# A change to a kernel

A Trainium2 kernel in raw Bass. Each change is traced through the code before it is run; then its result is given, and at the end why.

## The inputs

From the reference program:

~~~python
kernel_name = 'mk_adj_preln_d2_adj_r2_5cc257'
~~~

The reference program's inputs, by name, type and shape:

~~~text
x: float32 [128, 128, 384]
adj: float32 [128, 128, 128]
L0_gnn_Wq: float32 [384, 384]
L0_gnn_bq: float32 [384]
L0_gnn_Wk: float32 [384, 384]
L0_gnn_bk: float32 [384]
L0_gnn_Wv: float32 [384, 384]
L0_gnn_bv: float32 [384]
L0_gnn_beta: float32 []
L1_gnn_Wq: float32 [384, 384]
L1_gnn_Wk: float32 [384, 384]
L1_gnn_Wv: float32 [384, 384]
L1_gnn_bv: float32 [384]
L1_gnn_Wo: float32 [384, 384]
L1_gnn_bo: float32 [384]
~~~

## The kernel

This version passes the check below. Parts that the changes do not touch are left out, as marked.

~~~python
from contextlib import ExitStack
from itertools import count
import concourse.bass as bass
from concourse import mybir
F32 = mybir.dt.float32
F16 = mybir.dt.float16
ALU = mybir.AluOpType
ACT = mybir.ActivationFunctionType
AX = mybir.AxisListType
GRAPHS, NODES, DIM, HEADS = 128, 128, 384, 12
HEAD = DIM // HEADS
P = 128
KC = DIM // P
HC = P // HEAD
GROUP = 4
# ... lines 16 to 29 left out
SCALE = (float(HEAD) ** -0.5, float(DIM) ** -0.5)
# ... lines 31 to 33 left out
     (7, 7, 0), (4, 1, 0), (8, 3, 2), (0, 1, 12)),
    ((0, 6, 0), (2, 6, 0), (0, 7, 1), (7, 0, 5), (0, 4, 0), (9, 1, 6), (2, 2, 0), (1, 0, 2),
     (2, 7, 4), (0, 0, 2), (4, 0, 0), (7, 0, 3)),
)
PROJ_FIRST = ((0, 0, 0),) * 4 + ((4, 4, 3),) * 6 + ((4, 4, 4),) * 2
PROJ_LAST_QK = ((0, 4, 1), (1, 4, 0), (0, 4, 1), (4, 0, 1), (0, 4, 1), (5, 0, 1), (4, 1, 1), (2, 2, 1), (4, 4, 2),
                (2, 0, 0), (0, 0, 0), (0, 0, 0))
PROJ_LAST_V = ((0, 0, 5), (0, 0, 4), (0, 0, 0)) * GROUP
HIGH_AT = ((0, 1), (0, 1), (1, 0))
LOW_AT = ((0, 2), (0, 2), (1, 2))
MATMULS = 3 * KC
NORM_SLOTS = (0, 2, 3, 5)
STATS_AT = (0, 1)
MOMENTS_AT = (1, 1)
CENTRE_AT = (1, 2)
SPLIT_AT = (2, 0)
TURN_H_AT = (3, 1)
# ... lines 51 to 68 stand in the diff
LOW_ROWS_AT = (3, 0)
LOAD_SLOTS = ({}, {}, {0: 3, 3: 4, 6: 5, 9: 6}, {})
HIGH_SLOTS = ({2: 0, 3: 1, 5: 2}, {}, {3: 3, 6: 4, 9: 5}, {0: 6})
LOW_SLOTS = ({4: 0, 6: 1, 8: 2}, {}, {4: 3, 7: 4, 10: 5}, {1: 6})
class Unit:
    def __init__(self, n, layer, group, half, parity, side, last):
        self.n, self.layer, self.group, self.half, self.parity = n, layer, group, half, parity
        self.side, self.last = side, last
FIRST_UNITS = ((0, 0), (0, 1), (0, 2), (1, 0), (1, 1))
LAST_UNITS = ((0, GROUPS - 2), (0, GROUPS - 1), (1, GROUPS - 3), (1, GROUPS - 2), (1, GROUPS - 1))
def layer_and_group(n):
    if n < len(FIRST_UNITS):
        return FIRST_UNITS[n]
    if n >= UNITS - len(LAST_UNITS):
        return LAST_UNITS[n - UNITS + len(LAST_UNITS)]
    return (0, (n + 1) // 2) if n % 2 else (1, n // 2 - 1)
def unit(n):
    layer, group = layer_and_group(n)
    return Unit(n, layer, group, n // 2, n % 2, group % 2, layer_and_group(n - 1) if n > 0 else None)
def loop_unit(i, k, off):
    if off % 2:
        group = (off + 1) // 2 + k
        return Unit(i * 2 + (2 * k + off), 0, i + group, i + (k + (off - 1) // 2), 1, (FIRST_LOOP + group) % 2,
                    (1, i + (group - 2)))
    group = off // 2 - 1 + k
    return Unit(i * 2 + (2 * k + off), 1, i + group, i + (k + off // 2), 0, (FIRST_LOOP + group) % 2,
                (0, i + (group + 1)))
class Phase:
# ... lines 97 to 101 left out
    def counts(self):
        return self.table or PROJ[self.attend.layer]
    def part(self, s, r):
        if self.project is None:
# ... lines 106 to 164 left out
def some(value):
    return not isinstance(value, int) or value > 0
# ... lines 167 to 172 left out
def finished(p, s, place, at):
    u, c = unit_of_chunk(p, s - at[0])
    if u is None or place != at[1] or c % KC != KC - 1:
        return None, 0
    return u, c // KC
def normed_in(p, s, place, at):
    if p.norm is None or place != at[1] or s - at[0] not in p.norm_slots:
# ... lines 180 to 189 left out
def of_layer(u, b, layer):
    return u is not None and u.layer == layer
def build(nc, x, adj, w0q, b0q, w0k, b0k, w0v, b0v, beta, w1q, w1k, w1v, b1v, w1o, b1o, out):
    weights = (w0q, w0k, w0v, w1q, w1k, w1v, w1o)
    w_scale = (QK0_SCALE, QK0_SCALE, W_SCALE, W_SCALE, W_SCALE, W_SCALE, W_SCALE)
    with ExitStack() as ctx:
        def sb(name, shape, dt=F32):
            return ctx.enter_context(nc.sbuf_tensor(name, shape, dt))
        def sem(name):
            return ctx.enter_context(nc.semaphore(name))
        w_hi = [sb(f"w_hi{m}", [P, KC, DIM], F16) for m in range(WEIGHTS)]
        w_lo = [sb(f"w_lo{m}", [P, KC, DIM], F16) for m in range(WEIGHTS)]
        ident = sb("ident", [P, P])
# ... lines 203 to 210 left out
        bv_rows = [sb(f"bv_rows{m}", [P, DIM]) for m in range(2)]
        bo_rows = sb("bo_rows", [P, DIM])
        x_norm = sb("x_norm", [P, GROUP, DIM])
        x_res = sb("x_res", [P, GROUP, DIM])
        x_mid = sb("x_mid", [P, GROUP, DIM])
        x_mid_bo = [sb(f"x_mid_bo{b}", [P, GROUP, DIM]) for b in range(2)]
# ... lines 217 to 223 left out
        centred = [sb(f"centred{b}", [P, DIM]) for b in range(2)]
        h_rows32 = sb("h_rows32", [P, DIM])
        h_rows = [sb(f"h_rows{b}", [P, 2, DIM], F16) for b in range(2)]
        h = [sb(f"h{b}", [P, 2, KC, TOK], F16) for b in range(2)]
        part_hi = [sb(f"part_hi{t}", [P, KC, TOK], F16) for t in range(2)]
        part_lo = [sb(f"part_lo{t}", [P, KC, TOK], F16) for t in range(2)]
        stacked = [[sb(f"stack{t}{b}", [P, KC, HC, TOK], F16) for b in range(2)] for t in range(2)]
        v32 = [sb(f"v32{b}", [P, GROUP, DIM]) for b in range(2)]
        neg = [sb(f"neg{b}", [P, HC, NODES]) for b in range(2)]
        neg_max = sb("neg_max", [P, 2, HEADS])
        pair_sum = sb("pair_sum", [P, HC, NODES // 2])
        four_sum = [sb(f"four_sum{b}", [P, HEADS, NODES // 4]) for b in range(2)]
        row_sum = sb("row_sum", [P, HEADS])
        off_zero = sb("off_zero", [P, HEADS])
        live = sb("live", [P, HEADS])
        probs = [sb(f"probs{b}", [P, HC, NODES]) for b in range(2)]
        total = sb("total", [P, 2, HEADS])
# ... lines 241 to 249 stand in the diff
        o_rows = sb("o_rows", [P, HEADS, HEAD])
        result_rows = sb("result_rows", [P, GROUP, DIM])
        def bank(name):
            return ctx.enter_context(nc.psum_tensor(name, [P, 512], F32))
        job_bank = [bank("job_bank0"), bank("job_bank1")]
# ... lines 255 to 270 stand in the diff
                return u.n * 32
            return (u.n * 2 + b // 2) * 16
        def normed_rows(u, b):
            if u.layer == 1:
                return x_mid[:, b, :]
            return x_second[:, b, :] if isinstance(u.n, int) and u.n == 1 else x_norm[:, b, :]
        consts_in = sem("consts_in")
        weight_in = [sem(f"weight_in{m}") for m in range(WEIGHTS)]
        ident_zero = sem("ident_zero")
        ident_ready = sem("ident_ready")
        half_ready = sem("half_ready")
        cols_ready = sem("cols_ready")
        w_hi_ready = sem("w_hi_ready")
        w_lo_ready = sem("w_lo_ready")
        x_first_in = [sem(f"x_first_in{b}") for b in range(GROUP)]
        x_norm_in = sem("x_norm_in")
        x_second_in = sem("x_second_in")
# ... lines 288 to 298 left out
        h_high_ready = sem("h_high_ready")
        h_rows_ready = sem("h_rows_ready")
        h_turning = sem("h_turning")
        h_in = [sem(f"h_in{b}") for b in range(2)]
        job_done = sem("job_done")
        part_hi_ready = sem("part_hi_ready")
        part_lo_ready = sem("part_lo_ready")
        stack_in = [[sem(f"stack_in{c}{b}") for b in range(2)] for c in range(KC)]
        v_ready = sem("v_ready")
        scores_done = sem("scores_done")
        neg_ready = sem("neg_ready")
        pair_sum_done = sem("pair_sum_done")
        four_sum_done = sem("four_sum_done")
        row_sum_done = sem("row_sum_done")
        off_zero_done = sem("off_zero_done")
        live_done = sem("live_done")
        exp_done = sem("exp_done")
# ... lines 316 to 326 stand in the diff
        o_hi_ready = sem("o_hi_ready")
        o_lo_ready = sem("o_lo_ready")
        out_done = sem("out_done")
        result_ready = sem("result_ready")
        x_mid_ready = sem("x_mid_ready")
        x_mid_bo_ready = sem("x_mid_bo_ready")
        stored = [sem(f"stored{b}") for b in range(GROUP)]
        def staging(m):
            if m < 3:
                whole = stacked[m % 2][m // 2][:, :, :, :].rearrange("p c h t -> p (c h t)").bitcast(F32)
                return whole[:, 0:KC * DIM].rearrange("p (c n) -> p c n", c=KC)
            return (x_mid, x_mid_bo[0], x_mid_bo[1], result_rows)[m - 3][:, 0:KC, :]
        x_second = probs_t[1][:, :, :].rearrange("p h q -> p (h q)").rearrange("p (b d) -> p b d", b=GROUP)
        x_groups = x.rearrange("(g b) n d -> g n b d", b=GROUP)
        adj_groups = adj.rearrange("(g b) q k -> g q b k", b=GROUP)
        block = ctx.enter_context(nc.Block())
        @block.sync
        def _(sp):
            def load_first(b):
                sp.dma_start(x_norm[:, b, :], x[b]).then_inc(x_first_in[b], 16)
            load_first(0)
            load_first(1)
            def load_weight(m):
                sp.dma_start(staging(m), weights[m].rearrange("(c p) n -> p c n", p=P)).then_inc(weight_in[m], 16)
# ... lines 351 to 354 left out
            sp.dma_start(b_raw[0][:, :], b0q.rearrange("(c p) -> p c", p=P),
                         allow_slow_non_contiguous=True).then_inc(consts_in, 16)
            sp.dma_start(b_raw[1][:, :], b0k.rearrange("(c p) -> p c", p=P),
                         allow_slow_non_contiguous=True).then_inc(consts_in, 16)
            sp.dma_start(beta_raw[:, :], beta[0].partition_broadcast(P)).then_inc(consts_in, 16)
            sp.dma_start(bv_rows[0][:, :], b0v.partition_broadcast(P)).then_inc(consts_in, 16)
            sp.dma_start(bv_rows[1][:, :], b1v.partition_broadcast(P)).then_inc(consts_in, 16)
            sp.dma_start(bo_rows[:, :], b1o.partition_broadcast(P)).then_inc(consts_in, 16)
            load_weight(2)
            def stack(u, j):
                t, c = j % 2, j // 2
                if j == 0 and isinstance(u.n, int) and u.n == 0:
                    sp.wait_ge(w_lo_ready, 3)
                if j == 0 and some(u.n * SLOTS - SLOTS):
                    sp.wait_ge(scores_done, u.n * SLOTS - SLOTS)
                sp.wait_ge(part_hi_ready, u.n * QK_JOBS + (j + 1))
                for r in ((0, 2), (0, 1))[t]:
                    sp.dma_start(stacked[t][u.parity][HEAD * r:HEAD * (r + 1), c, :, :],
                                 part_hi[t][:, c, :]).then_inc(stack_in[c][u.parity], 16)
                r = (1, 2)[t]
# ... lines 375 to 380 stand in the diff
                        g = p.attend.group
                        if not isinstance(g, int) or g + 1 < GROUPS:
                            sp.wait_ge(bias_ready, g + 1)
                            sp.dma_start(adj0[:, :, :], adj_groups[g + 1]).then_inc(adj0_in, 16)
                    if s == 1 and p.look is not None and p.look.layer == 1:
                        u = p.look
                        sp.wait_ge(neg_ready, u.n * SLOTS - SLOTS)
                        sp.dma_start(adj1[u.side][:, :, :], adj_groups[u.group]).then_inc(adj1_in, 16)
                    for j in p.jobs_due(LOW_AT, s, 0):
# ... lines 390 to 395 stand in the diff
                            sp.dma_start(out[u.group * GROUP + b, :, :], result_rows[:, b, :]).then_inc(stored[b], 16)
                        u, b = normed_in(p, s, place, TURN_H_AT)
                        if u is not None:
                            sp.wait_ge(h_rows_ready, u.n * GROUP + (b + 1))
                            if b == 0 and some(u.n * JOBS - JOBS):
                                sp.wait_ge(job_done, u.n * JOBS - JOBS)
                            sp.sem_inc(h_turning, 1)
                            sp.dma_start_transpose(
                                h[u.parity][:, :, :, P * b:P * (b + 1)].rearrange("p l c t -> p (l c) t"),
                                rows_of(u, b)[:, :, :].rearrange("p l d -> p (l d)")).then_inc(h_in[b % 2], 16)
                    for place in (1, 2):
                        for j in p.jobs_due(LOW_AT, s, place):
                            if j < QK_JOBS:
                                stack(p.project, j)
                    if p.tail is not None and p.tail.layer == 0 and s == (4 if p.attend.layer == 0 else 6):
                        g = p.tail.group
                        if not isinstance(g, int) or g + 1 < GROUPS:
                            sp.wait_ge(x_mid_ready, g * GROUP + GROUP)
                            sp.dma_start(x_res[:, :, :], x_groups[g + 1]).then_inc(x_res_in, 16)
                    if s == 10 and p.norm is not None and p.norm.layer == 0:
                        g = p.norm.group
                        if isinstance(g, int) and g < 2:
                            if g == 1:
                                sp.wait_ge(centred_ready, GROUP)
                                sp.dma_start(x_norm[:, :, :], x_groups[2]).then_inc(x_norm_in, 16)
                        elif not isinstance(g, int) or g < GROUPS - 1:
                            sp.wait_ge(centred_ready, p.norm.n * GROUP + GROUP)
                            sp.dma_start(x_norm[:, :, :], x_groups[g + 1]).then_inc(x_norm_in, 16)
                    if p.weights == 0 and s == 5:
                        sp.dma_start(x_second, x_groups[1]).then_inc(x_second_in, 16)
                    if p.weights is not None and s in LOAD_SLOTS[p.weights]:
                        load_weight(LOAD_SLOTS[p.weights][s])
            phase(before()[0])
            sp.dma_start(adj0[:, :, :], adj_groups[0]).then_inc(adj0_in, 16)
            phase(before()[1])
            sp.dma_start(x_res[:, :, :], x_groups[0]).then_inc(x_res_in, 16)
            run_phases(sp, phase, 2)
            for b in range(GROUP):
                sp.wait_ge(stored[b], 16 * GROUPS)
        @block.gpsimd
        def _(pool):
# ... lines 437 to 439 left out
            pool.memset(ident[:, :], 0.0).then_inc(ident_zero, 1)
            pool.memset(minus_half[:, :], -0.5).then_inc(half_ready, 1)
            pool.wait_ge(ident_zero, 1)
            pool.affine_select(out=ident[:, :], in_=ident[:, :], compare_op=ALU.not_equal, fill=1.0, base=0,
# ... lines 444 to 449 left out
            def split(u, b):
# ... lines 451 to 456 left out
                if some(n):
                    pool.wait_ge(h_rows_ready, n)
                if some(turned_before(u, b)):
                    pool.wait_ge(h_in[b % 2], turned_before(u, b))
                carry()
                pool.tensor_scalar(h_rows[b % 2][:, 0, :], centred[b % 2][:, :], rstd[:, b:b + 1], 1.0,
                                   ALU.mult, ALU.mult).then_inc(h_halves_ready, 1)
                pool.tensor_scalar(h_rows32[:, :], centred[b % 2][:, :], rstd[:, b:b + 1], 1.0,
                                   ALU.mult, ALU.mult).then_inc(h_halves_ready, 1)
                pool.wait_ge(h_halves_ready, (n - SHARED_UNITS * GROUP) * 2 + 2)
                pool.tensor_tensor(h_rows[b % 2][:, 1, :], h_rows32[:, :], h_rows[b % 2][:, 0, :],
                                   ALU.subtract).then_inc(h_rows_ready, 1)
            def sum_scores(u, c):
                n = u.group * SLOTS + (c + 1)
                b, first = c // KC, c % KC * HC
                pool.wait_ge(neg_ready, chunk(u, c))
                if some(n - 1):
                    pool.wait_ge(four_sum_done, n - 1)
                pool.tensor_tensor(pair_sum[:, :, :], neg[c % 2][:, :, 0:NODES // 2], neg[c % 2][:, :, NODES // 2:NODES],
                                   ALU.add).then_inc(pair_sum_done, 1)
                if c % KC == 0 and some(u.group * GROUP + (b - 1)):
                    pool.wait_ge(row_sum_done, u.group * GROUP + (b - 1))
# ... lines 479 to 484 stand in the diff
                if isinstance(u.n, int) and u.n == 0:
                    pool.wait_ge(w_lo_ready, 4)
                if some(u.group * GROUP + (b + 1 - GROUP)):
                    pool.wait_ge(x_mid_bo_ready, u.group * GROUP + (b + 1 - GROUP))
                    pool.wait_ge(centred_ready, layer1_unit(u.group, -1) * GROUP + (b + 1))
                pool.tensor_tensor(x_mid[:, b, :], x_res[:, b, :], o_rows[:, :, :].rearrange("p h d -> p (h d)"),
                                   ALU.add).then_inc(x_mid_ready, 1)
            def add_out_bias(g, side, b):
                if b == 0 and isinstance(g, int) and g == 0:
                    pool.wait_ge(consts_in, 96)
                if isinstance(g, int) and g < 2:
                    pool.wait_ge(w_lo_ready, 5 + g)
                if some(g * GROUP + (b + 1 - 2 * GROUP)):
                    pool.wait_ge(result_ready, g * GROUP + (b + 1 - 2 * GROUP))
                pool.wait_ge(x_mid_ready, g * GROUP + (b + 1))
                pool.tensor_tensor(x_mid_bo[side][:, b, :], x_mid[:, b, :], bo_rows[:, :], ALU.add).then_inc(x_mid_bo_ready, 1)
            def phase(p):
                for s in range(SLOTS):
                    if of_layer(p.attend, s, 1):
                        sum_scores(p.attend, s)
                    for place in range(3):
# ... lines 506 to 511 stand in the diff
                            pool.tensor_tensor(o_lo[:, :, :], o_norm[:, :, :], o_hi[:, :, :],
                                               ALU.subtract).then_inc(o_lo_ready, 1)
                        u, b = normed_in(p, s, place, SPLIT_AT)
                        if u is not None:
                            split(u, b)
                    if p.keep is not None and s in KEEP_SLOTS:
                        add_out_bias(*p.keep, KEEP_SLOTS.index(s))
            run_phases(pool, phase)
        @block.scalar
        def _(act):
            def high_weight(m):
                act.wait_ge(weight_in[m], 16)
                act.activation(w_hi[m][:, :, :], staging(m), ACT.Copy, scale=w_scale[m]).then_inc(w_hi_ready, 1)
            def exponentials(u, c):
                n = chunk(u, c)
                act.wait_ge(neg_ready, n)
                if some(n - 2):
                    act.wait_ge(probs_turned, n - 2)
                b, first = c // KC % 2, c % KC * HC
                for h in range(HC):
                    last = act.activation(probs[c % 2][:, h, :], neg[c % 2][:, h, :], ACT.Exp,
                                          bias=neg_max[:, b, first + h:first + h + 1], scale=-1.0,
                                          accum_out=total[:, b, first + h:first + h + 1])
                last.then_inc(exp_done, 1)
            def high_part(u, j):
                n = u.n * QK_JOBS + j
                t, c = j % 2, j // 2
                act.wait_ge(job_done, u.n * JOBS + (j + 1))
                if t == 0 and some((u.half + u.parity) * STACK_DMAS * 16):
                    act.wait_ge(stack_in[c][1 - u.parity], (u.half + u.parity) * STACK_DMAS * 16)
                if u.layer == 0:
                    last = act.activation(part_hi[t][:, c, :], job_bank[j % 2][:, :], ACT.Identity,
                                          scale=1.0, bias=b_cols[t][:, c:c + 1])
                else:
                    scale = (SCALE[1] if t == 0 else 1.0) / W_SCALE
                    last = act.activation(part_hi[t][:, c, :], job_bank[j % 2][:, :], ACT.Copy, scale=scale)
                last.then_inc(part_hi_ready, 1)
            def copy_turned(u, c):
                act.wait_ge(probs_turned, chunk(u, c))
                b, first = c // KC, c % KC * HC
                if first == 0 and some(u.n * GROUP + b - 1):
                    act.wait_ge(pv_done, u.n * GROUP + b - 1)
                act.activation(probs_t[b % 2][:, first:first + HC, :].rearrange("p h q -> p (h q)"),
# ... lines 555 to 564 stand in the diff
                    act.wait_ge(out_done, u.group * GROUP + b)
                act.activation(o_hi[:, :, :], o_norm[:, :, :], ACT.Copy).then_inc(o_hi_ready, 1)
            def centre(u, b):
                n = u.n * GROUP + b
                act.wait_ge(shift_ready, n + 1)
                if isinstance(u.n, int) and u.n < SHARED_UNITS:
                    if u.n > 0:
                        act.wait_ge(h_rows_ready, n - 3)
                elif some(n - 1):
                    act.wait_ge(h_rows_ready, n - 1)
                act.activation(centred_of(u, b), normed_rows(u, b), ACT.Relu,
                               bias=shift_var[:, b, 0:1]).then_inc(centred_ready, 1)
            def high_rows(u, b):
                n = u.n * GROUP + b
                act.wait_ge(rstd_done, n + 1)
                act.wait_ge(centred_ready, n + 1)
                if turned_before(u, b) > 0:
                    act.wait_ge(h_in[b % 2], turned_before(u, b))
                act.activation(rows_of(u, b)[:, 0, :], centred_of(u, b), ACT.Copy,
                               scale=rstd[:, b:b + 1]).then_inc(h_high_ready, 1)
            def phase(p):
                for s in range(SLOTS):
                    for place in range(4):
                        if place == 1 and p.attend is not None:
                            exponentials(p.attend, s)
                        u, c = unit_of_chunk(p, s - 1)
                        if place == 2 and u is not None:
                            copy_turned(u, c)
                        u, b = finished(p, s, place, INV_T_AT)
                        if of_layer(u, b, 1):
                            copy_inverse(u, b)
                        u, b = finished(p, s, place, O_HI_AT)
                        if of_layer(u, b, 1):
                            high_o(u, b)
                        u, b = normed_in(p, s, place, CENTRE_AT)
                        if u is not None:
# ... lines 601 to 606 left out
                    if p.weights is not None and s in HIGH_SLOTS[p.weights]:
# ... lines 608 to 612 left out
        def _(dve):
# ... lines 614 to 616 left out
            def low_weight(m):
                dve.wait_ge(w_hi_ready, m + 1)
                dve.scalar_tensor_tensor(w_lo[m][:, :, :], staging(m), w_scale[m], w_hi[m][:, :, :],
                                         ALU.mult, ALU.subtract).then_inc(w_lo_ready, 1)
            def biased_scores(u, c):
                n = chunk(u, c)
                b, first = c // KC, c % KC * HC
                if c % KC == 0 and u.layer == 0:
                    dve.wait_ge(bias_ready, u.group + 1)
                if c == 0 and u.layer == 1:
                    dve.wait_ge(adj1_in, u.group * 16 + 16)
                dve.wait_ge(scores_done, n)
                if some(n - 2):
                    dve.wait_ge(exp_done, n - 2)
                if u.layer == 1 and some(u.group * SLOTS + (c - 1)):
                    dve.wait_ge(pair_sum_done, u.group * SLOTS + (c - 1))
                if u.layer == 0 and c < 2 and u.last is not None and u.last[0] == 1:
                    dve.wait_ge(pair_sum_done, u.last[1] * SLOTS + (c - 1 + SLOTS))
                carry()
                bias = (bias0 if u.layer == 0 else adj1[u.side])[:, b, :]
                for h in range(HC):
                    last = dve.tensor_tensor_reduce(
                        out=neg[c % 2][:, h, :], in0=score_bank[c % 2][:, P * h:P * (h + 1)], in1=bias,
                        scale=(-1.0 / SCORE0 if u.layer == 0 else -1.0), scalar=HUGE, op0=ALU.add, op1=ALU.min,
                        accum_out=neg_max[:, b % 2, first + h:first + h + 1])
                last.then_inc(neg_ready, 1)
            def build_bias(g, u):
                dve.wait_ge(adj0_in, g * 16 + 16)
                if u is not None:
                    dve.wait_ge(neg_ready, chunk(u, SLOTS - 1))
                dve.tensor_scalar(bias0[:, :, :], adj0[:, :, :], 0.0, MASKED * SCORE0, ALU.is_le,
                                  ALU.mult).then_inc(mask_ready, 1)
                dve.wait_ge(mask_ready, g + 1)
                dve.scalar_tensor_tensor(bias0[:, :, :], adj0[:, :, :], beta_cols[:, 0:1], bias0[:, :, :],
                                         ALU.mult, ALU.add).then_inc(bias_ready, 1)
            def norm_stats(u, b):
                if u.layer == 1:
                    dve.wait_ge(x_mid_ready, u.group * GROUP + (b + 1))
                elif isinstance(u.group, int) and u.group == 0:
                    dve.wait_ge(x_first_in[b], 16)
                elif isinstance(u.group, int) and u.group == 1:
# ... lines 658 to 661 left out
            def norm_moments(u, b):
# ... lines 663 to 666 left out
                if some(n - 3):
                    dve.wait_ge(h_rows_ready, n - 3)
                dve.wait_ge(moments_done, n + 1)
                dve.tensor_scalar(shift_var[:, b, 0:1], moments[:, 0:1], -1.0, None, ALU.mult)
                dve.tensor_scalar(shift_var[:, b, 1:2], moments[:, 1:2], EPS, None,
                                  ALU.add).then_inc(shift_ready, 1)
            def low_rows(u, b):
# ... lines 674 to 678 left out
                dve.scalar_tensor_tensor(rows_of(u, b)[:, 1, :], centred_of(u, b), rstd[:, b:b + 1],
                                         rows_of(u, b)[:, 0, :], ALU.mult, ALU.subtract).then_inc(h_rows_ready, 1)
            def inverse_sums(u, b):
                dve.wait_ge(exp_done, chunk(u, b * KC + KC - 1))
                n = u.group * GROUP + (b + 1)
                if u.layer == 0:
                    dve.reciprocal(inv0[:, b % 2, :], total[:, b % 2, :])
                    return
                dve.reciprocal(inv1[:, :], total[:, b % 2, :]).then_inc(inv1_done, 1)
                dve.wait_ge(four_sum_done, u.group * SLOTS + (b * KC + KC))
                dve.tensor_reduce(row_sum[:, :], four_sum[b % 2][:, :, :], AX.X, ALU.add).then_inc(row_sum_done, 1)
                dve.tensor_scalar(off_zero[:, :], neg_max[:, b % 2, :], 0.0, None, ALU.not_equal).then_inc(off_zero_done, 1)
                dve.wait_ge(inv1_done, n)
                dve.wait_ge(row_sum_done, n)
                dve.wait_ge(off_zero_done, n)
                dve.scalar_tensor_tensor(live[:, :], row_sum[:, :], 0.0, off_zero[:, :], ALU.not_equal,
                                         ALU.max).then_inc(live_done, 1)
# ... lines 696 to 704 stand in the diff
                if u.layer == 0:
                    last = dve.scalar_tensor_tensor(part_lo[t][:, c, :], job_bank[j % 2][:, :],
                                                    b_cols[t][:, c:c + 1], part_hi[t][:, c, :],
                                                    ALU.add, ALU.subtract)
                else:
                    scale = (SCALE[1] if t == 0 else 1.0) / W_SCALE
                    last = dve.scalar_tensor_tensor(part_lo[t][:, c, :], job_bank[j % 2][:, :], scale,
                                                    part_hi[t][:, c, :], ALU.mult, ALU.subtract)
                last.then_inc(part_lo_ready, 1)
            def take_v(u, b):
                dve.wait_ge(job_done, u.n * JOBS + (QK_JOBS + b + 1))
                if some(u.n * GROUP - GROUP):
                    dve.wait_ge(pv_done, u.n * GROUP - GROUP)
                dve.scalar_tensor_tensor(v32[u.parity][:, b, :], job_bank[b % 2][:, 0:DIM], 1.0 / W_SCALE,
# ... lines 719 to 734 stand in the diff
                if some(u.group * 16):
                    dve.wait_ge(stored[b], u.group * 16)
                dve.scalar_tensor_tensor(result_rows[:, b, :], post_bank[:, 0:DIM], 1.0 / W_SCALE, x_mid_bo[u.side][:, b, :],
                                         ALU.mult, ALU.add).then_inc(result_ready, 1)
            def make_rows(u, b):
# ... lines 740 to 746 stand in the diff
                bias_slot = SLOTS - 1 if p.attend is not None else 7
                for s in range(SLOTS + 1):
                    for place in range(3):
                        if s == SLOTS:
                            for j in p.jobs_due(LOW_AT, s, place):
                                take_v(p.project, j - QK_JOBS)
                            continue
                        u, c = unit_of_chunk(p, s + 1)
# ... lines 755 to 765 stand in the diff
                            else:
                                take_v(p.project, j - QK_JOBS)
                        if p.bias is not None and s == bias_slot and place == 0:
                            build_bias(p.bias, p.attend)
                        u, b = finished(p, s, place, RESULT_AT)
                        if of_layer(u, b, 1):
                            make_result(u, b)
                        u, b = finished(p, s, place, O_ROWS_AT)
                        if of_layer(u, b, 0):
                            make_rows(u, b)
                        u, b = normed_in(p, s, place, LOW_ROWS_AT)
                        if u is not None and shared(u):
                            low_rows(u, b)
                        u, b = normed_in(p, s, place, MOMENTS_AT)
                        if u is not None:
                            norm_moments(u, b)
                        u, b = finished(p, s, place, INVERSE_AT)
                        if u is not None:
                            inverse_sums(u, b)
                        u, b = normed_in(p, s, place, STATS_AT)
                        if u is not None:
                            norm_stats(u, b)
                    if p.weights is not None and s in LOW_SLOTS[p.weights]:
# ... lines 789 to 791 left out
            for t in range(2):
                dve.tensor_scalar(b_cols[t][:, :], b_raw[t][:, :], QK0_SCALE, None, ALU.mult).then_inc(cols_ready, 1)
            dve.tensor_scalar(beta_cols[:, :], beta_raw[:, :], SCORE0, None, ALU.mult).then_inc(cols_ready, 1)
# ... lines 795 to 797 left out
        def _(pe):
            pe.wait_ge(ident_ready, 1)
            def project(u, j, m):
# ... lines 801 to 806 left out
                if m == 0:
                    if j < 2:
                        if some(u.n * GROUP - GROUP + (3 + j)):
                            pe.wait_ge(v_ready, u.n * GROUP - GROUP + (3 + j))
                    elif j < QK_JOBS + 2:
# ... lines 812 to 815 left out
                if j < QK_JOBS:
                    w = u.layer * 3 + j % 2
# ... lines 818 to 821 left out
                else:
                    w = u.layer * 3 + 2
# ... lines 824 to 826 left out
                    to = job_bank[j % 2][:, 0:DIM]
                last = pe.matmul(to, stationary, moving, start=(m == 0), stop=(m == MATMULS - 1))
                if m == MATMULS - 1:
                    last.then_inc(job_done, 1)
            def scores(u, c):
                n = chunk(u, c)
                if c < KC:
                    pe.wait_ge(stack_in[c][u.parity], u.half * STACK_DMAS * 16 + STACK_DMAS * 16)
                if some(n - 2):
                    pe.wait_ge(neg_ready, n - 2)
                nodes = slice(P * (c // KC), P * (c // KC + 1))
                q, k = stacked[0][u.parity], stacked[1][u.parity]
                for h in range(HC):
                    last = pe.matmul(score_bank[c % 2][:, P * h:P * (h + 1)], q[0:3 * HEAD, c % KC, h, nodes],
                                     k[0:3 * HEAD, c % KC, h, nodes], start=True, stop=True)
                last.then_inc(scores_done, 1)
            def turn_probs(u, c):
                n = chunk(u, c)
                pe.wait_ge(exp_done, n)
                if some(n - 1):
                    pe.wait_ge(probs_t_ready, n - 1)
                for h in range(HC):
                    last = pe.transpose(pt_bank[:, P * h:P * (h + 1)], probs[c % 2][:, h, :], ident[:, :])
                last.then_inc(probs_turned, 1)
            def weigh_values(u, b):
# ... lines 852 to 888 stand in the diff
                    pe.matmul(post_bank[:, 0:DIM], o_hi[:, c, :], w_lo[6][:, c, :], start=False, stop=False)
                pe.wait_ge(o_lo_ready, n)
                for c in range(KC):
                    last = pe.matmul(post_bank[:, 0:DIM], o_lo[:, c, :], w_hi[6][:, c, :], start=False,
                                     stop=(c == KC - 1))
                last.then_inc(out_done, 1)
            def phase(p):
                for s in range(SLOTS):
                    for place in range(5):
                        u, c = unit_of_chunk(p, s + 2)
                        if place == SCORES_AT and u is not None:
                            scores(u, c)
# ... lines 901 to 912 stand in the diff
                        if place in (0, 2, 3):
                            for j, m in p.part(s, (0, 2, 3).index(place)):
                                project(p.project, j, m)
                        u, c = unit_of_chunk(p, s - 1)
                        if place == 1 and u is not None:
                            turn_probs(u, c)
            for p in before()[:4]:
                phase(p)
            pe.wait_ge(w_lo_ready, WEIGHTS)
            run_phases(pe, phase, 4)
NAMES = ("x", "adj", "L0_gnn_Wq", "L0_gnn_bq", "L0_gnn_Wk", "L0_gnn_bk", "L0_gnn_Wv", "L0_gnn_bv", "L0_gnn_beta",
         "L1_gnn_Wq", "L1_gnn_Wk", "L1_gnn_Wv", "L1_gnn_bv", "L1_gnn_Wo", "L1_gnn_bo")
TURNED = ("L1_gnn_Wq", "L1_gnn_Wk", "L1_gnn_Wv", "L1_gnn_Wo")
HEADS_INNERMOST = ("L0_gnn_Wq", "L0_gnn_bq", "L0_gnn_Wk", "L0_gnn_bk", "L1_gnn_Wq", "L1_gnn_Wk")
def kernel(**inputs):
    import concourse.bacc as bacc
    import numpy as np
# ... lines 930 to 932 left out
    for name in NAMES:
        a = np.transpose(inputs[name]) if name in TURNED else inputs[name]
        if name in HEADS_INNERMOST:
            a = a.reshape(a.shape[:-1] + (KC, HC, HEAD)).swapaxes(-1, -2).reshape(a.shape)
# ... lines 937 to 941 left out
    args.append(nc.dram_tensor("out_x", (GRAPHS, NODES, DIM), F32, kind="ExternalOutput").ap())
# ... lines 943 to 945 left out
~~~

## The check

Each version is built for the chip and then run in the instruction-level simulator with its race detector on. The run must end, and the outputs must be finite and agree with the reference within bounds. A version can fail by a data race, a semaphore race, a deadlock, NaN or inf, wrong values, a read of memory that it has not written, or a refusal by the build. The simulator fills memory that was never written with NaN and refuses most reads of bytes that still belong to an earlier tile.

## Change 1, to the kernel above

~~~diff
--- before.py
+++ after.py
@@ -51,18 +51,19 @@
 SCORES_AT = 4
 INVERSE_AT = (2, 0)
 WEIGH_AT = (2, 3)
-TURN_INV_AT = (2, 3)
+TURN_INV_AT = (2, 2)
 INV_T_AT = (2, 2)
+SPREAD_AT = (2, 1)
 O_T_AT = (3, 0)
-O_NORM_AT = (3, 2)
-O_HI_AT = (4, 0)
-O_LO_AT = (3, 1)
+O_NORM_AT = (5, 0)
+O_HI_AT = (5, 3)
+O_LO_AT = (5, 1)
 TURN_ROWS_AT = (3, 4)
 O_ROWS_AT = (4, 0)
 X_MID_AT = (4, 1)
-OUT_AT = (5, 1)
-RESULT_AT = (6, 0)
-STORE_AT = (9, 0)
+OUT_AT = (7, 1)
+RESULT_AT = (7, 2)
+STORE_AT = (10, 0)
 KEEP_SLOTS = (3, 5, 7, 9)
 NORM_SLOTS_FIRST = (0, 1, 2, 3)
 SHARED_UNITS = 2
@@ -241,9 +242,10 @@
         probs_t = [sb(f"probs_t{b}", [P, HEADS, NODES]) for b in range(2)]
         inv0 = sb("inv0", [P, 2, HEADS])
         inv1 = sb("inv1", [P, HEADS])
-        inv_wide = sb("inv_wide", [P, HEADS, HEAD])
+        inv_live = sb("inv_live", [P, HEADS])
+        inv_flat = [sb(f"inv_flat{b}", [HEADS, P]) for b in range(2)]
         inv_t = sb("inv_t", [P, KC, P])
-        o_t = sb("o_t", [P, KC, P])
+        o_t = [sb(f"o_t{b}", [P, KC, P]) for b in range(2)]
         o_norm = sb("o_norm", [P, KC, P])
         o_hi = sb("o_hi", [P, KC, P], F16)
         o_lo = sb("o_lo", [P, KC, P], F16)
@@ -255,16 +257,18 @@
         score_bank = [bank("score_bank0"), bank("score_bank1")]
         pt_bank = bank("pt_bank")
         o_bank = bank("o_bank")
+        row_bank = bank("row_bank")
         post_bank = bank("post_bank")
-        inv_bank = bank("inv_bank")
         def centred_of(u, b):
             if b < 2 or not shared(u):
                 return centred[b % 2][:, :]
-            return (o_rows, inv_wide)[b % 2][:, :, :].rearrange("p h d -> p (h d)")
+            if b == 2:
+                return o_rows[:, :, :].rearrange("p h d -> p (h d)")
+            return o_t[1][:, :, :].rearrange("p c q -> p (c q)")
         def rows_of(u, b):
             if b < 2 or not shared(u):
                 return h_rows[b % 2]
-            return (o_t, o_norm)[b % 2][:, :, :].rearrange("p c q -> p (c q)").bitcast(F16).rearrange(
+            return (o_t[0], o_norm)[b % 2][:, :, :].rearrange("p c q -> p (c q)").bitcast(F16).rearrange(
                 "p (l d) -> p l d", l=2)
         def turned_before(u, b):
             if isinstance(u.n, int) and u.n < SHARED_UNITS:
@@ -316,11 +320,13 @@
         probs_turned = sem("probs_turned")
         probs_t_ready = sem("probs_t_ready")
         pv_done = sem("pv_done")
-        o_taken = sem("o_taken")
+        o_taken = [sem(f"o_taken{layer}") for layer in range(2)]
         inv1_done = sem("inv1_done")
-        inv_wide_ready = sem("inv_wide_ready")
+        inv_live_ready = sem("inv_live_ready")
         inv_turned = sem("inv_turned")
-        inv_t_ready = sem("inv_t_ready")
+        inv_flat_ready = sem("inv_flat_ready")
+        inv_t_free = sem("inv_t_free")
+        inv_t_in = sem("inv_t_in")
         o_turned = sem("o_turned")
         o_rows_ready = sem("o_rows_ready")
         o_norm_ready = sem("o_norm_ready")
@@ -375,6 +381,15 @@
                 sp.wait_ge(part_lo_ready, u.n * QK_JOBS + (j + 1))
                 sp.dma_start(stacked[t][u.parity][HEAD * r:HEAD * (r + 1), c, :, :],
                              part_lo[t][:, c, :]).then_inc(stack_in[c][u.parity], 16)
+            def spread_inverse(u, b):
+                n = u.group * GROUP + (b + 1)
+                if some(n - 1):
+                    sp.wait_ge(o_norm_ready, n - 1)
+                sp.sem_inc(inv_t_free, 1)
+                sp.wait_ge(inv_flat_ready, n)
+                for c in range(KC):
+                    rows = inv_flat[b % 2][HC * c:HC * (c + 1), :].unsqueeze(1).to_broadcast([HC, HEAD, P])
+                    sp.dma_start(inv_t[:, c, :], rows).then_inc(inv_t_in, 16)
             def phase(p):
                 for s in range(SLOTS):
                     if s == 0 and p.attend is not None and p.attend.layer == 0:
@@ -390,6 +405,9 @@
                         if j < QK_JOBS:
                             stack(p.project, j)
                     for place in range(2):
+                        u, b = finished(p, s, place, SPREAD_AT)
+                        if of_layer(u, b, 1):
+                            spread_inverse(u, b)
                         u, b = finished(p, s, place, STORE_AT)
                         if of_layer(u, b, 1):
                             sp.wait_ge(result_ready, u.group * GROUP + (b + 1))
@@ -479,6 +497,14 @@
                 pool.wait_ge(pair_sum_done, n)
                 pool.tensor_tensor(four_sum[b % 2][:, first:first + HC, :], pair_sum[:, :, 0:NODES // 4],
                                    pair_sum[:, :, NODES // 4:NODES // 2], ALU.add).then_inc(four_sum_done, 1)
+            def norm_o(u, b):
+                n = u.group * GROUP + (b + 1)
+                pool.wait_ge(o_taken[1], n)
+                pool.wait_ge(inv_t_in, n * 48)
+                if some(n - 1):
+                    pool.wait_ge(o_lo_ready, n - 1)
+                pool.tensor_tensor(o_norm[:, :, :], o_t[b % 2][:, :, :], inv_t[:, :, :],
+                                   ALU.mult).then_inc(o_norm_ready, 1)
             def add_rows(u, b):
                 pool.wait_ge(x_res_in, u.group * 16 + 16)
                 pool.wait_ge(o_rows_ready, u.group * GROUP + (b + 1))
@@ -506,6 +532,9 @@
                         u, b = finished(p, s, place, X_MID_AT)
                         if of_layer(u, b, 0):
                             add_rows(u, b)
+                        u, b = finished(p, s, place, O_NORM_AT)
+                        if of_layer(u, b, 1):
+                            norm_o(u, b)
                         u, b = finished(p, s, place, O_LO_AT)
                         if of_layer(u, b, 1):
                             pool.wait_ge(o_hi_ready, u.group * GROUP + (b + 1))
@@ -555,10 +584,9 @@
                                pt_bank[:, :], ACT.Copy).then_inc(probs_t_ready, 1)
             def copy_inverse(u, b):
                 act.wait_ge(inv_turned, u.group * GROUP + (b + 1))
-                if some(u.group * GROUP + b):
-                    act.wait_ge(o_norm_ready, u.group * GROUP + b)
-                act.activation(inv_t[:, :, :].rearrange("p c q -> p (c q)"), inv_bank[:, 0:DIM],
-                               ACT.Copy).then_inc(inv_t_ready, 1)
+                if some(u.group * GROUP + (b - 1)):
+                    act.wait_ge(o_norm_ready, u.group * GROUP + (b - 1))
+                act.activation(inv_flat[b % 2][:, :], row_bank[0:HEADS, 0:P], ACT.Copy).then_inc(inv_flat_ready, 1)
             def high_o(u, b):
                 act.wait_ge(o_norm_ready, u.group * GROUP + (b + 1))
                 if some(u.group * GROUP + b):
@@ -696,9 +724,7 @@
                 if some(n - 1):
                     dve.wait_ge(inv_turned, n - 1)
                 dve.wait_ge(live_done, n)
-                dve.tensor_tensor(inv_wide[:, :, :], live[:, :].unsqueeze(2).to_broadcast([P, HEADS, HEAD]),
-                                  inv1[:, :].unsqueeze(2).to_broadcast([P, HEADS, HEAD]),
-                                  ALU.mult).then_inc(inv_wide_ready, 1)
+                dve.tensor_tensor(inv_live[:, :], live[:, :], inv1[:, :], ALU.mult).then_inc(inv_live_ready, 1)
             def low_part(u, j):
                 t, c = j % 2, j // 2
                 dve.wait_ge(part_hi_ready, u.n * QK_JOBS + (j + 1))
@@ -719,16 +745,13 @@
                                          bv_rows[u.layer][:, :], ALU.mult, ALU.add).then_inc(v_ready, 1)
             def take_o(u, b):
                 dve.wait_ge(pv_done, u.n * GROUP + (b + 1))
-                if some(u.group * GROUP + b):
-                    dve.wait_ge(o_turned, u.group * GROUP + b)
-                dve.tensor_copy(o_t[:, :, :].rearrange("p c q -> p (c q)"), o_bank[:, 0:DIM]).then_inc(o_taken, 1)
-            def norm_o(u, b):
-                dve.wait_ge(pv_done, u.n * GROUP + (b + 1))
-                dve.wait_ge(inv_t_ready, u.group * GROUP + (b + 1))
-                if some(u.group * GROUP + b):
-                    dve.wait_ge(o_lo_ready, u.group * GROUP + b)
-                dve.tensor_tensor(o_norm[:, :, :].rearrange("p c q -> p (c q)"), o_bank[:, 0:DIM],
-                                  inv_t[:, :, :].rearrange("p c q -> p (c q)"), ALU.mult).then_inc(o_norm_ready, 1)
+                used = (o_turned, o_norm_ready)
+                if b > 1:
+                    dve.wait_ge(used[u.layer], u.group * GROUP + (b - 1))
+                elif u.last is not None:
+                    dve.wait_ge(used[u.last[0]], u.last[1] * GROUP + (b + 3))
+                dve.tensor_copy(o_t[b % 2][:, :, :].rearrange("p c q -> p (c q)"),
+                                o_bank[:, 0:DIM]).then_inc(o_taken[u.layer], 1)
             def make_result(u, b):
                 dve.wait_ge(out_done, u.group * GROUP + (b + 1))
                 dve.wait_ge(x_mid_bo_ready, u.group * GROUP + (b + 1))
@@ -740,7 +763,7 @@
                 dve.wait_ge(o_turned, u.group * GROUP + (b + 1))
                 if some(u.group * GROUP + b):
                     dve.wait_ge(x_mid_ready, u.group * GROUP + b)
-                dve.tensor_tensor(o_rows[:, :, :], post_bank[:, 0:DIM].rearrange("p (h d) -> p h d", h=HEADS),
+                dve.tensor_tensor(o_rows[:, :, :], row_bank[:, 0:DIM].rearrange("p (h d) -> p h d", h=HEADS),
                                   inv0[:, b % 2, :].unsqueeze(2).to_broadcast([P, HEADS, HEAD]),
                                   ALU.mult).then_inc(o_rows_ready, 1)
             def phase(p):
@@ -755,11 +778,8 @@
                         if place == 1 and u is not None:
                             biased_scores(u, c)
                         u, b = finished(p, s, place, O_T_AT)
-                        if of_layer(u, b, 0):
+                        if u is not None:
                             take_o(u, b)
-                        u, b = finished(p, s, place, O_NORM_AT)
-                        if of_layer(u, b, 1):
-                            norm_o(u, b)
                         for j in p.jobs_due(LOW_AT, s, place):
                             if j < QK_JOBS:
                                 low_part(p.project, j)
@@ -852,37 +872,34 @@
                 pe.wait_ge(probs_t_ready, chunk(u, b * KC + KC - 1))
                 pe.wait_ge(v_ready, u.n * GROUP + (b + 1))
                 if b > 0:
-                    pe.wait_ge(o_norm_ready if u.layer == 1 else o_taken, u.group * GROUP + b)
+                    pe.wait_ge(o_taken[u.layer], u.group * GROUP + b)
                 elif u.last is not None:
-                    pe.wait_ge(o_norm_ready if u.last[0] == 1 else o_taken, u.last[1] * GROUP + GROUP)
+                    pe.wait_ge(o_taken[u.last[0]], u.last[1] * GROUP + GROUP)
                 for h in range(HEADS):
                     d, f = HEAD * (h % HC), P * (h // HC)
                     last = pe.matmul(o_bank[d:d + HEAD, f:f + P], v32[u.parity][:, b, HEAD * h:HEAD * (h + 1)],
                                      probs_t[b % 2][:, h, :], start=True, stop=True)
                 last.then_inc(pv_done, 1)
-            def free_post_bank(u, b):
+            def free_row_bank(u, b):
+                read = (o_rows_ready, inv_flat_ready)
                 if b > 0:
-                    pe.wait_ge(result_ready if u.layer == 1 else o_rows_ready, u.group * GROUP + b)
+                    pe.wait_ge(read[u.layer], u.group * GROUP + b)
                 elif u.last is not None:
-                    pe.wait_ge(result_ready if u.last[0] == 1 else o_rows_ready, u.last[1] * GROUP + GROUP)
+                    pe.wait_ge(read[u.last[0]], u.last[1] * GROUP + GROUP)
             def turn_rows(u, b):
-                pe.wait_ge(o_taken, u.group * GROUP + (b + 1))
-                free_post_bank(u, b)
+                pe.wait_ge(o_taken[0], u.group * GROUP + (b + 1))
+                free_row_bank(u, b)
                 for c in range(KC):
-                    last = pe.transpose(post_bank[:, P * c:P * (c + 1)], o_t[:, c, :], ident[:, :])
+                    last = pe.transpose(row_bank[:, P * c:P * (c + 1)], o_t[b % 2][:, c, :], ident[:, :])
                 last.then_inc(o_turned, 1)
             def turn_inverse(u, b):
-                pe.wait_ge(inv_wide_ready, u.group * GROUP + (b + 1))
-                if some(u.group * GROUP + b):
-                    pe.wait_ge(inv_t_ready, u.group * GROUP + b)
-                for c in range(KC):
-                    last = pe.transpose(inv_bank[:, P * c:P * (c + 1)],
-                                        inv_wide[:, HC * c:HC * (c + 1), :].rearrange("p h d -> p (h d)"),
-                                        ident[:, :])
-                last.then_inc(inv_turned, 1)
+                pe.wait_ge(inv_live_ready, u.group * GROUP + (b + 1))
+                free_row_bank(u, b)
+                pe.transpose(row_bank[0:HEADS, 0:P], inv_live[:, :], ident[:, :]).then_inc(inv_turned, 1)
             def project_out(u, b):
                 n = u.group * GROUP + (b + 1)
-                free_post_bank(u, b)
+                if some(n - 1):
+                    pe.wait_ge(result_ready, n - 1)
                 pe.wait_ge(o_hi_ready, n)
                 for c in range(KC):
                     pe.matmul(post_bank[:, 0:DIM], o_hi[:, c, :], w_hi[6][:, c, :], start=(c == 0), stop=False)
@@ -901,12 +918,12 @@
                         u, b = finished(p, s, place, TURN_ROWS_AT)
                         if of_layer(u, b, 0):
                             turn_rows(u, b)
+                        u, b = finished(p, s, place, TURN_INV_AT)
+                        if of_layer(u, b, 1):
+                            turn_inverse(u, b)
                         u, b = finished(p, s, place, WEIGH_AT)
                         if u is not None:
                             weigh_values(u, b)
-                        u, b = finished(p, s, place, TURN_INV_AT)
-                        if of_layer(u, b, 1):
-                            turn_inverse(u, b)
                         u, b = finished(p, s, place, OUT_AT)
                         if of_layer(u, b, 1):
                             project_out(u, b)
~~~

### Trace

1. Hunks in order.
   - Constants: the slots of the layer 1 tail move. `SPREAD_AT` is new; norm, hi and lo go to offset 5, out and result to 7, store to 10.
   - SBUF: `inv_wide` goes. `inv_live` [128,12], `inv_flat` 2×[12,128] and a second `o_t` come.
   - PSUM: `row_bank` replaces `inv_bank`.
   - Aliases: `centred_of` b=3 becomes `o_t[1]`; `rows_of` b=2 becomes `o_t[0]`.
   - Semaphores: `o_taken` per layer, `inv_live_ready`, `inv_flat_ready`, `inv_t_free`, `inv_t_in`.
   - SP: `spread_inverse`, three broadcast DMAs into `inv_t`.
   - Pool: `norm_o` arrives from DVE.
   - ACT: `copy_inverse` fills `inv_flat`.
   - DVE: `inv_live`; `take_o` for both layers; `make_rows` reads `row_bank`.
   - PE: `free_row_bank`, a 12-column `turn_inverse`, `project_out` alone on `post_bank`.

2. Space. PSUM: job 2, score 2, pt, o, row, post = 8 banks, the full count and no more. SBUF changes: −1536 (`inv_wide`) +1536 (`o_t[1]`) +48 +1024 = +1072 bytes. Large buffers, with the unseen adj/bias tensors taken as 8192: weights 32256; x buffers 30720; centred and rows 7680; h 12288; parts 12288; stacked 49152; v32 12288; neg, pair, four, probs 12288; probs_t 12288; inv_t/o_t/o_norm/o_hi/o_lo 7680; o_rows and result 7680; bias rows and ident 5120. These total 209920. `inv_flat` and the small listed statistics add about 1550, giving about 211470 against about 208 KiB. The remaining small tensors are left out; their names suggest a few hundred bytes. Tight, with no excess shown.

3. Is the inverse laid out correctly? `weigh_values` puts head h at partitions `HEAD * (h % HC)` and columns `P * (h // HC)`, so partition p, chunk c belongs to head 4c + p//32. The DMA source `inv_flat[HC*c:HC*(c+1), :]` broadcast to [4,32,128] runs as head, repeat, q, and its flat row 32h+e meets partition 32h+e of `inv_t[:, c, :]`. The values match. The source repeats through a zero step, not a partition step; the Trainium skill's DMA page allows a repeated source. Unequal shapes with the same element order are already used by `stack` ([128,512] into [32,4,512]).

4. `inv_turned`: input [128,12], identity [128,128], output `row_bank[0:12, 0:128]`, fp32. ACT reads exactly that region into `inv_flat[b % 2][:, :]`, so all 12 partitions are written before the DMA reads them.

5. Could a later DMA's increments meet `inv_t_in >= n*48`? Three DMAs give 48 per block. SP issues block n after `o_norm_ready >= n-1`, and Pool gave that only after `inv_t_in >= (n-1)*48`. For n=1: 48; n=2: 96; last n=128: 6144. No two blocks are in flight together. The same wait protects `inv_t` from overwrite.

6. `inv_flat` reuse. `copy_inverse` waits `o_norm_ready >= group*4+b-1`, which is n-2. Block n-2's norm had waited for its DMAs, so the source reads have finished. At g=0, b=0 and 1 the values are -1 and 0, and both skip. At g=0, b=2 the wait is 1, the block that used buffer 0.

7. `o_t` reuse. For b=2 the wait is `group*4+1`, the block with b=0. For b=0 after another unit it is `last*4+3`, its b=2; for b=1 it is `last*4+4`, its b=3. The counter follows the previous unit's layer: `o_turned` when PE read it, `o_norm_ready` when Pool read it. Unit 0 has no previous unit.

8. Does unit 0's `take_o` strike unit 1's alias in `o_t[1]`? That alias is used in unit 1's norm, with early slots 0 to 3, before unit 0's attention reaches b=1. ACT's later exponentials and DVE's later bias work feed `pv_done`, on which `take_o` waits; DVE's own `low_rows` stands earlier in its strict FIFO. The precise waits of `low_rows` are left out. The `o_t[0]` and `o_norm` aliases keep their former role, with first layer 1 use much later.

9. `row_bank` sharing. `free_row_bank` takes `o_rows_ready` or `inv_flat_ready` of the previous block, by layer. Layer 0's last turn is at slot 14, next phase slot 2 place 4; layer 1's first inverse is at slot 4 place 2. Layer 1's last is slot 13, next slot 1; layer 0's first is slot 5. PE order therefore agrees with `u.last`, and each reader has finished before the next write. `post_bank` has layer 1 only, and `result_ready >= n-1` guards it. `o_bank` is released by `o_taken` per layer; the old norm's role moved into `take_o`, which waits `pv_done`.

10. `o_norm`, `o_hi`, `o_lo`: Pool waits `o_lo_ready >= n-1` before `o_norm`; that low part waited for `o_hi_ready >= n-1`, so both readers are over. `high_o` waits `out_done >= n-1`; `o_lo` waits `o_hi_ready >= n`, so PE has finished with the old low part too. Pool's own read of `o_norm` across cores is covered, since `o_hi_ready >= n` implies `o_norm_ready >= n`. Both Pool operands are SBUF, legal for GpSimd.

11. Cycles? For b: DVE inverse, PE turn, ACT copy and SP spread stand at slot 3b+4; `take_o` at 3b+5; Pool norm, ACT high, Pool low at 3b+7; PE out at 3b+9 place 1, DVE result at 3b+9 place 2; store at 3b+12. SP's wait at slot 3b+4 is for Pool's norm of b-1, at slot 3b+4 place 0, fed by the spread three slots earlier. Pool's `split` at slots 2,4,5,7 needs transposes two rows back (SP slots 3,5,6,8), all before any SP wait on it. `high_o` at ACT place 3 follows that slot's exponentials and `copy_turned`, so Pool's low wait does not hold back the scores.

12. Late results: b=3 moves to slot 18, next slot 6 place 2, its store to slot 9. `add_out_bias` needs results two groups back; with keeps at slots 3,5,7,9, even the tail phase gives them at 9, 0, 3, 6. Every place number lies inside its engine's range (ACT 3 of 4, SP 1 of 2, DVE 2 of 3).

13. `inv_live`: rewritten after `inv_turned >= n-1`; `live_done` and `inv1_done` are both waited before the product. No order is lost here.

14. Weighing: no printed line gives a race, a cycle or a wrong value. The riskiest new access is the broadcast DMA into `inv_t`, closed by `sp.wait_ge(o_norm_ready, n - 1)` and `pool.wait_ge(inv_t_in, n * 48)`. The remaining doubts are the tight SBUF total and the unseen lines. A pass is forecast.

Verdict before the run: it passes the check (chance of passing: 84 in 100).

### Result

The version passed the check.

## Why change 1 passed

A near version failed with a data race:

~~~text
PsumBankConflict: PSUM bank conflict (core 0): Activation READ(o_bank) and the earlier PE WRITE(o_bank) both use PSUM bank 5, partitions 0-31, and nothing orders them: the earlier instruction is PE instruction #916 and engine Activation is only synchronized with PE instructions through #905.
Prior Instruction I-29466 :  PE Matmult out=[dt.float32@o_bank_set+256:[[512, 32], [1, 128]]] in=[dt.float32@probs_t0_set+1024:[[1536, 128], [1, 128]], dt.float32@v321_set+256:[[1536, 128], [1, 32]]] start_tensor_calc=True stop_tensor_calc=True tile_size=(128, 32) tile_position=(0, 0) 
[cut]
~~~

From that version to this one:

~~~diff
--- before.py
+++ after.py
@@ -587,5 +587,5 @@
                 if some(u.group * GROUP + (b - 1)):
                     act.wait_ge(o_norm_ready, u.group * GROUP + (b - 1))
-                act.activation(inv_flat[b % 2][:, :], o_bank[0:HEADS, DIM:DIM + P], ACT.Copy).then_inc(inv_flat_ready, 1)
+                act.activation(inv_flat[b % 2][:, :], row_bank[0:HEADS, 0:P], ACT.Copy).then_inc(inv_flat_ready, 1)
             def high_o(u, b):
                 act.wait_ge(o_norm_ready, u.group * GROUP + (b + 1))
@@ -869,13 +869,11 @@
                     last = pe.transpose(pt_bank[:, P * h:P * (h + 1)], probs[c % 2][:, h, :], ident[:, :])
                 last.then_inc(probs_turned, 1)
-            def free_o_bank(u, b):
+            def weigh_values(u, b):
+                pe.wait_ge(probs_t_ready, chunk(u, b * KC + KC - 1))
+                pe.wait_ge(v_ready, u.n * GROUP + (b + 1))
                 if b > 0:
                     pe.wait_ge(o_taken[u.layer], u.group * GROUP + b)
                 elif u.last is not None:
                     pe.wait_ge(o_taken[u.last[0]], u.last[1] * GROUP + GROUP)
-            def weigh_values(u, b):
-                pe.wait_ge(probs_t_ready, chunk(u, b * KC + KC - 1))
-                pe.wait_ge(v_ready, u.n * GROUP + (b + 1))
-                free_o_bank(u, b)
                 for h in range(HEADS):
                     d, f = HEAD * (h % HC), P * (h // HC)
@@ -883,19 +881,20 @@
                                      probs_t[b % 2][:, h, :], start=True, stop=True)
                 last.then_inc(pv_done, 1)
+            def free_row_bank(u, b):
+                read = (o_rows_ready, inv_flat_ready)
+                if b > 0:
+                    pe.wait_ge(read[u.layer], u.group * GROUP + b)
+                elif u.last is not None:
+                    pe.wait_ge(read[u.last[0]], u.last[1] * GROUP + GROUP)
             def turn_rows(u, b):
-                n = u.group * GROUP + (b + 1)
-                pe.wait_ge(o_taken[0], n)
-                if some(n - 1):
-                    pe.wait_ge(o_rows_ready, n - 1)
+                pe.wait_ge(o_taken[0], u.group * GROUP + (b + 1))
+                free_row_bank(u, b)
                 for c in range(KC):
                     last = pe.transpose(row_bank[:, P * c:P * (c + 1)], o_t[b % 2][:, c, :], ident[:, :])
                 last.then_inc(o_turned, 1)
             def turn_inverse(u, b):
-                n = u.group * GROUP + (b + 1)
-                pe.wait_ge(inv_live_ready, n)
-                free_o_bank(u, b)
-                if some(n - 1):
-                    pe.wait_ge(inv_flat_ready, n - 1)
-                pe.transpose(o_bank[0:HEADS, DIM:DIM + P], inv_live[:, :], ident[:, :]).then_inc(inv_turned, 1)
+                pe.wait_ge(inv_live_ready, u.group * GROUP + (b + 1))
+                free_row_bank(u, b)
+                pe.transpose(row_bank[0:HEADS, 0:P], inv_live[:, :], ident[:, :]).then_inc(inv_turned, 1)
             def project_out(u, b):
                 n = u.group * GROUP + (b + 1)
~~~

The easiest place to break was where the transposed inverse sits in PSUM. In the near version `turn_inverse` wrote `o_bank[0:HEADS, DIM:DIM + P]` and ACT copied it out. For the bank, `weigh_values` waited only on `o_taken`, which DVE gives; its `v_ready` is also DVE's, and its `probs_t_ready` comes from a copy that ACT makes one slot before the inverse copy. So nothing held its matmuls until `inv_flat_ready`.

The message names ACT's read and PE instruction #916, which writes `o_bank` at +256 on partitions 0-31. Its operand offsets (`probs_t0` +1024, `v321` +256) are head 8 of a block b=0. #905, the last PE instruction ACT was ordered after, is the `project` matmul that ends job 3, two after the inverse transpose. The columns differ (256-383 against 384-511), but the rule, from the message and the Trainium skill's PSUM page, counts bank and quadrant.

Here the inverse goes to `row_bank[0:HEADS, 0:P]`, which `weigh_values` never touches. Its only PE writers, `turn_rows` and `turn_inverse`, both call `free_row_bank`, which waits `read[u.layer]` or `read[u.last[0]]`: `o_rows_ready` after DVE's read, `inv_flat_ready` after ACT's. Each reader starts only after `o_turned` or `inv_turned`, so write and read alternate.

On a chip. No chip run of this version is shown, and a pass in the simulator leaves that open.

The trace in hindsight. The forecast was right. Step 9 decided it: it followed `row_bank` across units (layer 0's last turn at slot 14, that is slot 2, before the inverse at slot 4; slot 13, that is slot 1, before the turn at slot 5) and tied each next write to its reader. Step 14 ranked the broadcast DMA as riskiest; the near run shows the bank shared with a reader was the live danger.

No step's conclusion is false, but step 12 slips in a detail: the result at slot 9, for b=0, falls in the unit's own phase, and only those at 0, 3 and 6 fall in the tail phase. Step 2's total rests on left-out tensors and step 8 on the left-out waits of `low_rows`. The pass shows that the space fits, and that the checker accepts the alias and the zero-step DMA source.

To carry over. When a small transpose result moves into a PSUM bank that other matmuls write, check that every later PE write to that bank and quadrant is ordered after the reader, directly or through another engine's wait, even where the columns are disjoint.
